# Placement of the start-up memsets for the stacked Q and K operands in the mixing stage (Pool and Vector prologues, `fixed_set`)

A Trainium2 kernel in raw Bass, reviewed for correctness before it was run.

## The reference

~~~python
import numpy as np
import jax
import jax.numpy as jnp
def _softmax(x, axis=-1):
    return jax.nn.softmax(x, axis=axis)
def _gelu(x):
    return jax.nn.gelu(x, approximate=True)
def _silu(x):
    return jax.nn.silu(x)
def _sigmoid(x):
    return jax.nn.sigmoid(x)
def _layernorm(x, axis=-1, eps=1e-05):
    m = jnp.mean(x, axis=axis, keepdims=True)
    v = jnp.var(x, axis=axis, keepdims=True)
    return (x - m) / jnp.sqrt(v + eps)
def _scatter_add(tgt, idx, src, axis=0):
    return tgt.at[idx].add(src)
def _segment_sum(src, seg, n):
    return jax.ops.segment_sum(src, seg, n)
kernel_name = 'mk_decoder_postln_d1_seqx_r4_0be323'
def setup_inputs(seed: int=0):
    np.random.seed(seed)
    _w = jnp.asarray
    def _rec_inputs():
        import jax
        import jax.numpy as jnp
        _rk = jax.random.key(seed)
        x = -0.0002928 + 1 * jax.random.normal(jax.random.fold_in(_rk, 1), (16, 256, 256), jnp.float32)
        _lenS = 256 - jax.random.randint(jax.random.fold_in(_rk, 7), (16,), 0, max(1, 256 // 4) + 1, jnp.int32)
        _lenS2 = 256 - jax.random.randint(jax.random.fold_in(_rk, 8), (16,), 0, max(1, 256 // 4) + 1, jnp.int32)
        _ctx_1024P = jax.random.normal(jax.random.fold_in(_rk, 11), (16, 16, 256), jnp.float32)
        _ctx_1024c = jax.random.dirichlet(jax.random.fold_in(_rk, 511), 0.3 * jnp.ones((16,), jnp.float32), (16, 256))
        _ctx_1024t = jnp.einsum('bsk,bkd->bsd', _ctx_1024c, _ctx_1024P)
        _ctx_1024t = _ctx_1024t * jax.lax.rsqrt(jnp.mean(jnp.square(_ctx_1024t)) + 1e-12) * 0.953939
        ctx_1024 = -1.39393e-06 + 0.999914 * (_ctx_1024t + 0.3 * jax.random.normal(jax.random.fold_in(_rk, 611), (16, 256, 256), jnp.float32))
        return (x, ctx_1024)
    x, ctx_1024 = _rec_inputs()
    def _L0_attn_setup():
        import jax, jax.numpy as jnp
        import numpy as np
        STATE_DIM = 256
        INPUT_DIM = 256
        OUTPUT_DIM = 256
        BATCH = 8
        SEQ = 512
        key = jax.random.key(seed)
        k_x, k_a, k_b, k_w, k_bias = jax.random.split(key, 5)
        x = jax.random.normal(k_x, (BATCH, SEQ, INPUT_DIM), dtype=jnp.float32)
        A = jax.random.uniform(k_a, (STATE_DIM,), dtype=jnp.float32, minval=0.0, maxval=0.99)
        B = jax.random.normal(k_b, (STATE_DIM, INPUT_DIM), dtype=jnp.float32) / np.sqrt(INPUT_DIM)
        W = jax.random.normal(k_w, (OUTPUT_DIM, STATE_DIM), dtype=jnp.float32) / np.sqrt(STATE_DIM)
        b = jax.random.normal(k_bias, (OUTPUT_DIM,), dtype=jnp.float32) * 0.01
        return {'x': x, 'A': A, 'B': B, 'W': W, 'b': b}
    _L0_attn_all = _L0_attn_setup()
    _L0_attn_in = {k: v for k, v in _L0_attn_all.items() if k in ('A', 'B', 'W', 'b')}
    del _L0_attn_all
    def _L0_xattn_setup():
        import jax, jax.numpy as jnp
        import numpy as np
        H = 16
        D_MODEL = 256
        D_K = D_MODEL // H
        WINDOW = 50
        ROPE_BASE = 10000.0
        def _rope_tables(seq_len, dim, dtype):
            inv_freq = 1.0 / ROPE_BASE ** (jnp.arange(0, dim, 2, dtype=jnp.float32) / dim)
            t = jnp.arange(seq_len, dtype=jnp.float32)
            freqs = t[:, None] * inv_freq[None, :]
            emb = jnp.concatenate([freqs, freqs], axis=-1)
            return (jnp.cos(emb).astype(dtype), jnp.sin(emb).astype(dtype))
        def _rotate_half(x):
            d = x.shape[-1] // 2
            return jnp.concatenate([-x[..., d:], x[..., :d]], axis=-1)
        key = jax.random.key(seed)
        ks = jax.random.split(key, 11)
        B, S = (2, 512)
        scale = 1.0 / np.sqrt(D_MODEL)
        inp = {'query': jax.random.normal(ks[0], (B, S, D_MODEL), jnp.float32), 'key': jax.random.normal(ks[1], (B, S, D_MODEL), jnp.float32), 'value': jax.random.normal(ks[2], (B, S, D_MODEL), jnp.float32), 'Wq': jax.random.normal(ks[3], (D_MODEL, D_MODEL), jnp.float32) * scale, 'bq': jnp.zeros((D_MODEL,), jnp.float32), 'Wk': jax.random.normal(ks[4], (D_MODEL, D_MODEL), jnp.float32) * scale, 'bk': jnp.zeros((D_MODEL,), jnp.float32), 'Wv': jax.random.normal(ks[5], (D_MODEL, D_MODEL), jnp.float32) * scale, 'bv': jnp.zeros((D_MODEL,), jnp.float32), 'Wo': jax.random.normal(ks[6], (D_MODEL, D_MODEL), jnp.float32) * scale, 'bo': jnp.zeros((D_MODEL,), jnp.float32)}
        return inp
    _L0_xattn_all = _L0_xattn_setup()
    _L0_xattn_in = {k: v for k, v in _L0_xattn_all.items() if k in ('Wq', 'bq', 'Wk', 'bk', 'Wv', 'bv', 'Wo', 'bo')}
    del _L0_xattn_all
    def _L0_ffn_setup():
        import jax, jax.numpy as jnp
        import numpy as np
        import math
        B, S, D = (4, 512, 256)
        E, DFF = (16, 512)
        CAP_FACTOR = 2.0
        ROUTER_HIDDEN = 128
        CAPACITY = int(math.ceil(S * CAP_FACTOR / E))
        key = jax.random.key(seed)
        ks = jax.random.split(key, 6)
        def uinit(k, shape, fan_in):
            bound = math.sqrt(3.0) * math.sqrt(1.0 / 3.0) / math.sqrt(fan_in)
            return jax.random.uniform(k, shape, jnp.float32, -bound, bound)
        return {'hidden_states': jax.random.normal(ks[0], (B, S, D), jnp.float32), 'router_w1': jax.random.normal(ks[1], (D, ROUTER_HIDDEN), jnp.float32) / math.sqrt(D), 'router_w2': jax.random.normal(ks[2], (ROUTER_HIDDEN, E), jnp.float32) / math.sqrt(ROUTER_HIDDEN), 'w1': uinit(ks[3], (E, D, DFF), D), 'w2': uinit(ks[4], (E, D, DFF), D), 'w3': uinit(ks[5], (E, DFF, D), DFF)}
    _L0_ffn_all = _L0_ffn_setup()
    _L0_ffn_in = {k: v for k, v in _L0_ffn_all.items() if k in ('router_w1', 'router_w2', 'w1', 'w2', 'w3')}
    del _L0_ffn_all
    return {'x': x, 'ctx_1024': ctx_1024, 'L0_attn_A': _L0_attn_in['A'], 'L0_attn_B': _L0_attn_in['B'], 'L0_attn_W': _L0_attn_in['W'], 'L0_attn_b': _L0_attn_in['b'], 'L0_xattn_Wq': _L0_xattn_in['Wq'], 'L0_xattn_bq': _L0_xattn_in['bq'], 'L0_xattn_Wk': _L0_xattn_in['Wk'], 'L0_xattn_bk': _L0_xattn_in['bk'], 'L0_xattn_Wv': _L0_xattn_in['Wv'], 'L0_xattn_bv': _L0_xattn_in['bv'], 'L0_xattn_Wo': _L0_xattn_in['Wo'], 'L0_xattn_bo': _L0_xattn_in['bo'], 'L0_ffn_router_w1': _L0_ffn_in['router_w1'], 'L0_ffn_router_w2': _L0_ffn_in['router_w2'], 'L0_ffn_w1': _L0_ffn_in['w1'], 'L0_ffn_w2': _L0_ffn_in['w2'], 'L0_ffn_w3': _L0_ffn_in['w3']}
def reference(x, ctx_1024, L0_attn_A, L0_attn_B, L0_attn_W, L0_attn_b, L0_xattn_Wq, L0_xattn_bq, L0_xattn_Wk, L0_xattn_bk, L0_xattn_Wv, L0_xattn_bv, L0_xattn_Wo, L0_xattn_bo, L0_ffn_router_w1, L0_ffn_router_w2, L0_ffn_w1, L0_ffn_w2, L0_ffn_w3):
    import jax
    import jax.numpy as jnp
    def _L0_attn_ref(x, A, B, W, b):
        import jax, jax.numpy as jnp
        import numpy as np
        STATE_DIM = 256
        INPUT_DIM = 256
        OUTPUT_DIM = 256
        BATCH = 8
        SEQ = 512
        u = jnp.einsum('bld,nd->bln', x, B)
        aa = jnp.broadcast_to(A, u.shape)
        def combine(c1, c2):
            a1, b1 = c1
            a2, b2 = c2
            return (a1 * a2, a2 * b1 + b2)
        _, h = jax.lax.associative_scan(combine, (aa, u), axis=1)
        return jnp.einsum('bln,on->blo', h, W) + b
    def _L0_xattn_ref(query, key, value, Wq, bq, Wk, bk, Wv, bv, Wo, bo):
        import jax, jax.numpy as jnp
        import numpy as np
        H = 16
        D_MODEL = 256
        D_K = D_MODEL // H
        WINDOW = 50
        ROPE_BASE = 10000.0
        def _rope_tables(seq_len, dim, dtype):
            inv_freq = 1.0 / ROPE_BASE ** (jnp.arange(0, dim, 2, dtype=jnp.float32) / dim)
            t = jnp.arange(seq_len, dtype=jnp.float32)
            freqs = t[:, None] * inv_freq[None, :]
            emb = jnp.concatenate([freqs, freqs], axis=-1)
            return (jnp.cos(emb).astype(dtype), jnp.sin(emb).astype(dtype))
        def _rotate_half(x):
            d = x.shape[-1] // 2
            return jnp.concatenate([-x[..., d:], x[..., :d]], axis=-1)
        B, S, _ = query.shape
        def proj(x, W, b):
            return (x @ W.T + b).reshape(B, S, H, D_K).transpose(0, 2, 1, 3)
        q = proj(query, Wq, bq)
        k = proj(key, Wk, bk)
        v = proj(value, Wv, bv)
        cos, sin = _rope_tables(S, D_K, q.dtype)
        q = q * cos + _rotate_half(q) * sin
        k = k * cos + _rotate_half(k) * sin
        scores = jnp.einsum('bhqd,bhkd->bhqk', q, k) / np.sqrt(D_K)
        idx = jnp.arange(S)
        dist = jnp.abs(idx[None, :] - idx[:, None])
        scores = jnp.where(dist <= WINDOW, scores, jnp.asarray(-1000000000.0, scores.dtype))
        p = jax.nn.softmax(scores, axis=-1)
        out = jnp.einsum('bhqk,bhkd->bhqd', p, v)
        out = out.transpose(0, 2, 1, 3).reshape(B, S, D_MODEL)
        return out @ Wo.T + bo
    def _L0_ffn_ref(hidden_states, router_w1, router_w2, w1, w2, w3):
        import jax, jax.numpy as jnp
        import numpy as np
        import math
        B, S, D = (4, 512, 256)
        E, DFF = (16, 512)
        CAP_FACTOR = 2.0
        ROUTER_HIDDEN = 128
        CAPACITY = int(math.ceil(S * CAP_FACTOR / E))
        b, s, d = hidden_states.shape
        e = w1.shape[0]
        cap = CAPACITY
        router_logits = jax.nn.silu(hidden_states @ router_w1) @ router_w2
        expert_probs = jax.nn.softmax(router_logits.transpose(0, 2, 1), axis=-1)
        expert_weights, token_indices = jax.lax.top_k(expert_probs, cap)
        expert_weights = expert_weights / (expert_weights.sum(-1, keepdims=True) + 1e-09)
        expert_inputs = jax.vmap(lambda h, i: h[i])(hidden_states, token_indices)
        gate = jax.nn.silu(jnp.einsum('becd,edf->becf', expert_inputs, w1))
        value = jnp.einsum('becd,edf->becf', expert_inputs, w2)
        expert_out = jnp.einsum('becf,efd->becd', gate * value, w3)
        weighted = expert_out * expert_weights[..., None]
        def combine(idx, vals):
            return jnp.zeros((s, d), vals.dtype).at[idx.reshape(-1)].add(vals.reshape(-1, d))
        output = jax.vmap(combine)(token_indices, weighted)
        return output
    x = _layernorm(x + _L0_attn_ref(x, L0_attn_A, L0_attn_B, L0_attn_W, L0_attn_b), axis=-1)
    x = _layernorm(x + _L0_xattn_ref(x, ctx_1024, ctx_1024, L0_xattn_Wq, L0_xattn_bq, L0_xattn_Wk, L0_xattn_bk, L0_xattn_Wv, L0_xattn_bv, L0_xattn_Wo, L0_xattn_bo), axis=-1)
    x = _layernorm(x + _L0_ffn_ref(x, L0_ffn_router_w1, L0_ffn_router_w2, L0_ffn_w1, L0_ffn_w2, L0_ffn_w3), axis=-1)
    return x
_drawn_inputs = setup_inputs
def setup_inputs(seed=0):
    import zlib
    import numpy as np
    out = dict(_drawn_inputs(seed))
    spreads = {'L0_xattn_bq': (0.0, 0.403),
     'L0_xattn_bk': (0.0, 0.8),
     'L0_xattn_bv': (0.0, 0.1),
     'L0_xattn_bo': (0.0, 0.1)}
    factors = {'L0_attn_b': 8.0,
     'L0_ffn_router_w1': 8.0,
     'L0_ffn_router_w2': 8.0,
     'L0_ffn_w1': 8.0,
     'L0_ffn_w2': 8.0,
     'L0_ffn_w3': 8.0}
    for name, (base, spread) in spreads.items():
        noise = np.random.default_rng([zlib.crc32(name.encode()), seed]).standard_normal(out[name].shape)
        drawn = base * np.exp(spread * noise) if base else spread * noise
        out[name] = jnp.asarray(drawn.astype(out[name].dtype))
    for name, factor in factors.items():
        out[name] = (out[name] * factor).astype(out[name].dtype)
    return out
~~~

## The kernel before

This version failed with a data race:

~~~text
RaceCondition: Serialization hazard (Pool instruction with Q7 core 6 writing SBUF partitions 96-111 then Pool instruction with Q7 core 0 writing SBUF partitions 96-111): the earlier instruction is Pool instruction #7 and engine Pool is only synchronized with Pool instructions through #4 when the current instruction issues; two Q7 cores both reading, or both writing, the same 16 SBUF partitions at the same time can corrupt data and hang the Pool engine (seen on trn2 hardware). Make the Pool engine wait for the earlier instruction's completion before it issues the current one.
Earlier instruction:
I-560 :  PL TensorTensor wait:S[const_b_mix]>=16 out=[dt.float32@xb_set:[[512, 128], [1, 512]]] in=[dt.float32@xin0_set:[[512, 128], [1, 512]], dt.float32@b_mix_set:[[256, 128], [0, 2], [1, 256]]] op=AluOpType.add  update:S[xb_ready]++1
Current instruction:
I-561 :  PL Memset out=[dt.float32@k_stack0_set+196608:[[2048, 32], [1, 2048]]] mode=Const constant=1065353216  update:S[fixed_set]++1
~~~

Parts that the change does not touch are left out, as marked.

~~~python
from contextlib import ExitStack
import concourse.bass as bass
from concourse import mybir
F32 = mybir.dt.float32
F32R = mybir.dt.float32r
U32 = mybir.dt.uint32
BF16 = mybir.dt.bfloat16
ALU = mybir.AluOpType
ACT = mybir.ActivationFunctionType
AX = mybir.AxisListType
P = 128
NB = 16
S = 256
D = 256
KT = D // P
TT = S // P
NH = 16
DH = D // NH
HG = 4
NG = NH // HG
WINDOW = 50
SPAN = P + WINDOW
FIRST = P - WINDOW
LAG = 10
HID = 128
NE = 16
CAP = 64
FF = 512
FT = FF // P
NC2 = NB // 2
EPS = 1e-5
MASKED = -4e9
BIG = 3e38
class Iter:
# ... lines 35 to 42 left out
    def batch(self, d):
        return not self.fixed or 0 <= self.i + d < NB
    def at_least(self, n):
        return not self.fixed or self.i >= n
def counts(value):
    return not isinstance(value, int) or value > 0
def estimate_deviation(act, var, log, guess, chain, before, ready):
    act.activation(log, var, ACT.Ln, bias=EPS).then_inc(chain, 1)
# ... lines 51 to 63 left out
def mixing(nc, dram, keep):
    with ExitStack() as ctx:
        def sb(name, *shape, dt=F32):
            return ctx.enter_context(nc.sbuf_tensor(name, [P, *shape], dt))
        def ps(name):
            return ctx.enter_context(nc.psum_tensor(name, [P, 512], F32))
        def sem(name):
            return ctx.enter_context(nc.semaphore(name))
# ... lines 72 to 97 left out
        STACK = 3 * DH
        TOP = 2 * STACK
        q_stack = [sb(f"q_stack{n}", 2, NH // 2, S, dt=F32R) for n in range(2)]
        k_stack = [sb(f"k_stack{n}", NH // 2, S, dt=F32R) for n in range(2)]
        vp = [sb(f"vp{n}", TT, NH, 2 * DH) for n in range(2)]
        scored = sb("scored", TT, SPAN)
# ... lines 104 to 122 left out
        c_in = [sem(f"c_in{n}") for n in range(2)]
        fixed_set = sem("fixed_set")
        ORDER = (("X", "Q", "U", "OX"), ("K", "O", "Y", "V", "R"))
        ready, freed = ({n: sem(f"{what}_{n}") for names in ORDER for n in names} for what in ("ready", "freed"))
        FREED_EARLY = {"OX": 1, "R": 1}
# ... lines 128 to 144 left out
        FIXED = 4 + 2 + NG
        PARTS = (("high", "high", "low"), ("high", "low", "high"))
        STACK_DMAS = 2 * 3
        block = ctx.enter_context(nc.Block())
        DELAY = {"U": -2, "Y": -2, "X": -1, "K": -1, "Q": -1, "V": -1, "O": 2, "OX": 2, "R": 2}
# ... lines 150 to 155 left out
        def earlier(it, name):
            names = ORDER[0] if name in ORDER[0] else ORDER[1]
            n = names.index(name)
            for back in range(1, len(names) + 1):
                other, before = names[(n - back) % len(names)], int(back > n)
                if not it.fixed or 0 <= it.i - before - DELAY[other] < NB:
                    return other, before
            return None, 0
# ... lines 164 to 168 left out
        def _(sp):
# ... lines 170 to 180 left out
            sp.dma_start(sin[:], dram["sin"]).then_inc(const_in["rope"], 16)
            sp.dma_start(wq[:], weight("WqT")).then_inc(const_in["wq"], 16)
            load_x(1, 1)
            sp.dma_start(wv[:], weight("WvT")).then_inc(const_in["wv"], 16)
            sp.wait_ge(wo_zeroed, 1)
            for q in range(HG):
                sp.dma_start(wo[32 * q:32 * q + DH, :, :], wo_rows[q]).then_inc(const_in["wo"], 16)
            sp.dma_start(wo[DH:DH + 1, 0, :], dram["bo"].partition_broadcast(1)).then_inc(const_in["wo"], 16)
            sp.dma_start(rw1[:], weight("rw1")).then_inc(const_in["rw1"], 16)
            sp.wait_ge(fixed_set, FIXED)
            def met():
                sp.sem_inc(sp_met, 1)
            def maxima(it, g):
                if has(it, g):
                    sp.wait_ge(nmax_kept, it.lin(NG, g + 1))
                    met()
                    par = (it.r + (g < 0)) % 2
                    f = 2 * (g % NG)
                    for a in range(2):
                        sp.dma_start(q_stack[par][TOP:TOP + 1, a, f:f + 2, :].bitcast(F32),
                                     nmaxT[g % 2][HG * a:HG * a + HG, :].bitcast(F32)).then_inc(nmax_in, 16)
            def stack(it, which):
                par = (it.r + 1) % 2
                if it.at_least(1):
                    sp.wait_ge(scoreT_ready, it.lin(NH, 0))
                for kind, part, landed in (("high", high, high_ready), ("low", low, low_ready)):
                    sp.wait_ge(landed[which], it.lin(1, 2))
                    met()
                    for c in range(3):
                        if PARTS[which][c] == kind:
                            for a in range(2):
                                rows = slice(STACK * a + DH * c, STACK * a + DH * c + DH)
                                dst = q_stack[par][rows, a] if which else k_stack[par][rows]
                                src = part[which][64 * a:64 * a + 64].rearrange("p f s -> p (f s)")
                                sp.dma_start(dst.rearrange("d (k f) s -> d k (f s)", f=KT).bitcast(F32),
                                             src.bitcast(F32)).then_inc(stacked[which], 16)
            def step(it):
                maxima(it, -1)
                if it.batch(2):
                    if it.at_least(0):
                        sp.wait_ge(ready["V"], uses(it, "V", 1))
                        met()
                        sp.wait_ge(xb_ready, it.lin(1, 1))
                        met()
                        load_x(it.r % 2, it.lin(1, 2))
                    load_c(it.r % 2, it.lin(1, 2))
                maxima(it, 0)
                if there(it, "K"):
                    stack(it, 0)
                maxima(it, 1)
                if there(it, "Q"):
                    stack(it, 1)
                if there(it, "O"):
                    sp.wait_ge(x2_ready, it.lin(1, -1))
                    sp.wait_ge(ready["OX"], uses(it, "OX"))
                    met()
                    sp.dma_start(dram["x2"][bass.ds(it.lin(S, -2 * S), S), :].rearrange("(t p) d -> p t d", p=P),
                                 x2cur[:]).then_inc(x2_kept, 16)
                maxima(it, 2)
            for i in (-1, 0, 1):
                step(Iter(0, i, 4))
            with sp.Fori(0, 3) as j:
                for r in (2, 3, 4, 5):
                    step(Iter(j, r, 4))
            for i in (14, 15, 16, 17):
                step(Iter(0, i, 4))
            sp.wait_ge(x2_kept, 16 * NB + 1)
        @block.gpsimd
        def _(pool):
            nc.gpsimd.memset(wo[:], 0.0).then_inc(wo_zeroed, 1)
            def met():
                pool.sem_inc(pool_met, 1)
            def rotate(it, which):
                pool.wait_ge(freed["KQ"[which]], uses(it, "KQ"[which]))
                nc.gpsimd.tensor_tensor(rope[:], raw[which][:], cos[:].unsqueeze(1).to_broadcast([P, KT, S]),
                                        ALU.mult).then_inc(rope_chain, 1)
                pool.wait_ge(rope_chain, it.lin(2, 3 + which))
                pool.wait_ge(rot_ready[which], it.lin(1, 2))
                nc.gpsimd.tensor_tensor(raw[which][:], rope[:], rot[which][:], ALU.add).then_inc(turned[which], 1)
            def lower(it, which):
                pool.wait_ge(high_ready[which], it.lin(1, 2))
                nc.gpsimd.tensor_tensor(low[which][:], raw[which][:], high[which][:].bitcast(F32),
                                        ALU.subtract).then_inc(low_ready[which], 1)
            def inverse_deviation(it, n):
                pool.wait_ge(guess_ready[n], uses(it, n))
                refine_deviation(pool, met, mv[n][:, :, 1], guess[n][:], newton[n][:], rstd[n][:],
                                 newton_chain[n], it.lin(3, -3 * DELAY[n]), rstd_ready[n])
            def inverse_sums(it, g):
                b = g % 2
                pool.wait_ge(rough_ready, it.lin(NG, g + 1))
                nc.gpsimd.tensor_tensor(inverse[b][:], sums[b][:], rough[b][:], ALU.mult).then_inc(inverse_chain, 1)
                pool.wait_ge(inverse_chain, it.lin(2 * NG, 2 * g + 1))
                met()
                nc.gpsimd.tensor_scalar(inverse[b][:], inverse[b][:], -1.0, 2.0, ALU.mult, ALU.add).then_inc(inverse_chain, 1)
                pool.wait_ge(inverse_chain, it.lin(2 * NG, 2 * g + 2))
                nc.gpsimd.tensor_tensor(inverse[b][:], inverse[b][:], rough[b][:], ALU.mult).then_inc(inverse_ready, 1)
            def step(it):
                behind = it.batch(-1)
                if behind:
                    inverse_sums(it, -4)
                if there(it, "K"):
                    if not it.at_least(0):
                        pool.wait_ge(const_in["rope"], 32)
                    rotate(it, 0)
                if behind:
                    inverse_sums(it, -3)
                if there(it, "Q"):
                    lower(it, 0)
                    rotate(it, 1)
                if there(it, "O"):
                    inverse_deviation(it, "O")
                if behind:
                    inverse_sums(it, -2)
                if there(it, "Q"):
                    lower(it, 1)
                if there(it, "U"):
                    par = it.r % 2
                    pool.wait_ge(x_in[par], it.pairs(32, 2))
                    if not it.at_least(-1):
                        pool.wait_ge(const_in["b_mix"], 16)
                    else:
                        pool.wait_ge(x1_ready, it.lin(1, 2))
                    nc.gpsimd.tensor_tensor(xb[:], xin[par][:], b_mix[:].unsqueeze(1).to_broadcast([P, TT, D]),
                                            ALU.add).then_inc(xb_ready, 1)
                    if not it.at_least(-1):
                        for n in range(2):
                            nc.gpsimd.memset(k_stack[n][TOP:P].bitcast(F32), 1.0).then_inc(fixed_set, 1)
                            nc.gpsimd.memset(q_stack[n][:].bitcast(F32), 0.0).then_inc(fixed_set, 1)
                if there(it, "Y"):
                    inverse_deviation(it, "Y")
                if behind:
                    inverse_sums(it, -1)
            for i in (-2, -1, 0, 1):
                step(Iter(0, i, 4))
            with pool.Fori(0, 3) as j:
                for r in (2, 3, 4, 5):
                    step(Iter(j, r, 4))
            for i in (14, 15, 16, 17):
                step(Iter(0, i, 4))
        @block.tensor
        def _(pe):
            def first_use(it, name, const, n=1):
                if it.fixed and it.i == DELAY[name]:
                    pe.wait_ge(const_in[const], 16 * n)
            def begin(it, name):
                other, before = earlier(it, name)
                if other is not None:
                    pe.wait_ge(freed[other], uses(it, other, before) + FREED_EARLY.get(other, 0))
                return bank(name)
            def heads(it, t):
                if it.batch(0):
                    par = it.r % 2
                    if counts(it.lin(NH, t - 1)):
                        pe.wait_ge(scored_ready, it.lin(NH, t - 1))
                    if t == 0:
                        for s in stacked:
                            pe.wait_ge(s, it.lin(16 * STACK_DMAS, 16 * STACK_DMAS))
                    for q in range(TT):
                        mm = nc.tensor.matmul(score[t % 2][:, q * SPAN:(q + 1) * SPAN],
                                              q_stack[par][0:TOP, t % 2, t // 2, q * P:(q + 1) * P],
                                              k_stack[par][0:TOP, t // 2, q * FIRST:q * FIRST + SPAN], start=True, stop=True)
                    mm.then_inc(score_ready, 1)
            def turn_maxima(it, t):
                g = group(t, 5)
                if has(it, g):
                    pe.wait_ge(scored_ready, it.lin(NH, HG * (g + 1)))
                    if counts(it.lin(NG, g - 3)):
                        pe.wait_ge(attnT_ready, it.lin(NG, g - 3))
                    nc.tensor.transpose(attn[g % 2][0:32, S:S + P], nmax[g % NG][:], ident[:]).then_inc(nmax_turned, 1)
            def turned_heads(it, t):
                u = t - LAG
                if has(it, u):
                    par = (it.r + (u < 0)) % 2
                    g, v = u // HG, u % NH
                    if counts(it.lin(NH, u - 1)):
                        pe.wait_ge(probs_ready, it.lin(NH, u - 1))
                    if u % HG == 0:
                        pe.wait_ge(nmax_in, it.lin(32 * NG, 32 * (g + 1)))
                    f, k = v // 2, v % 2
                    out = scoreT[v % 2][:, 0:2 * SPAN]
                    nc.tensor.matmul(out, ident_bf[:], band_bf[:, k, :].unsqueeze(1).to_broadcast([P, 2, SPAN]),
                                     start=True, stop=False)
                    nc.tensor.matmul(out, k_stack[par][0:TOP + 1, f, k * P:(k + 1) * P],
                                     q_stack[par][0:TOP + 1, :, f, k * FIRST:k * FIRST + SPAN],
                                     start=False, stop=True).then_inc(scoreT_ready, 1)
            def gather(it, t):
                g = group(t, 15)
                if has(it, g):
                    vpar = (it.r + (g < 0)) % 2
                    pe.wait_ge(probs_ready, it.lin(NH, HG * (g + 1)))
                    pe.wait_ge(freed["V"], it.lin(1, 1 if g >= 0 else 0))
                    if has(it, g + 3):
                        pe.wait_ge(nmax_kept, it.lin(NG, g + 3))
                    else:
                        pe.wait_ge(attnT_ready, it.lin(NG, g - 1))
                    for k in range(TT):
                        for q in range(HG):
                            mm = nc.tensor.matmul(attn[g % 2][32 * q:32 * q + 32, k * FIRST:k * FIRST + SPAN],
# ... lines 379 to 463 left out
        def _(act):
# ... lines 465 to 488 left out
                if has(it, g):
                    act.wait_ge(nmax_turned, it.lin(NG, g + 1))
                    if counts(it.lin(32 * NG, 32 * (g - 1))):
                        act.wait_ge(nmax_in, it.lin(32 * NG, 32 * (g - 1)))
                    nc.scalar.copy(nmaxT[g % 2][0:2 * HG, :], attn[g % 2][0:2 * HG, S:S + P]).then_inc(nmax_kept, 1)
            def invert_sums(it, t):
                g = group(t, 17)
                if has(it, g):
                    act.wait_ge(sums_ready, it.lin(NG, g + 1))
                    nc.scalar.activation(sums_log[:], sums[g % 2][:], ACT.Ln).then_inc(sums_log_ready, 1)
                    act.wait_ge(sums_log_ready, it.lin(NG, g + 1))
                    nc.scalar.activation(rough[g % 2][:], sums_log[:], ACT.Exp, scale=-1.0).then_inc(rough_ready, 1)
            def estimate(it, n):
                act.wait_ge(ln_chain[n], it.lin(2, 2 - 2 * DELAY[n]))
                estimate_deviation(act, mv[n][:, :, 1], log[n][:], guess[n][:], log_chain[n], it.lin(1, -DELAY[n]), guess_ready[n])
            def biased(it, which):
                name, bias = "KQ"[which], (bk, bq)[which]
                act.wait_ge(ready[name], uses(it, name))
                if it.at_least(0):
                    act.wait_ge(low_ready[which], it.lin(1, 1))
                for k in range(KT):
                    a = nc.scalar.activation(raw[which][:, k, :], bank(name)[:, k * S:(k + 1) * S],
                                             ACT.Identity, bias=bias[:, k:k + 1])
                a.then_inc(freed[name], 1)
            def heighten(it, which):
                act.wait_ge(turned[which], it.lin(1, 2))
                if it.at_least(0):
                    act.wait_ge(stacked[which], it.lin(16 * STACK_DMAS, 16 * STACK_DMAS))
                nc.scalar.copy(high[which][:], raw[which][:]).then_inc(high_ready[which], 1)
            def columns(it, name, out):
                act.wait_ge(ready[name], uses(it, name))
                nc.scalar.copy(out[:].rearrange("p k s -> p (k s)"), bank(name)[:]).then_inc(freed[name], 1)
            def step(it):
                fill = it.fixed and it.i == -1
                for t in range(NH):
                    exponentials(it, t)
                    if t in (2, 6, 10, 14):
                        keep_maxima(it, t)
                    if t == (1 if fill else 2) and there(it, "K"):
                        biased(it, 0)
                    if t == 1 and there(it, "X"):
                        columns(it, "X", x1T)
                    if t in (1, 5, 9, 13):
                        invert_sums(it, t)
                    if t == 4 and there(it, "Q"):
                        biased(it, 1)
                    if t == 6 and there(it, "K"):
                        heighten(it, 0)
                    if t == 8 and there(it, "O"):
                        estimate(it, "O")
                    if t == 10 and there(it, "Q"):
                        heighten(it, 1)
                    if t == 13 and there(it, "OX"):
                        columns(it, "OX", x2T)
                    if t == 14 and there(it, "Y"):
                        estimate(it, "Y")
                    if t == 15 and there(it, "R"):
                        act.wait_ge(ready["R"], uses(it, "R"))
                        nc.scalar.copy(r1[:, bass.ds(it.lin(S, -2 * S), S)], bank("R")[:, 0:S]).then_inc(freed["R"], 1)
            for i in (-2, -1, 0, 1):
                step(Iter(0, i, 4))
            with act.Fori(0, 3) as j:
                for r in (2, 3, 4, 5):
                    step(Iter(j, r, 4))
            for i in (14, 15, 16, 17):
                step(Iter(0, i, 4))
        @block.vector
        def _(dve):
            for n in range(2):
                nc.vector.memset(vp[n][:], 1.0).then_inc(fixed_set, 1)
            for n in range(NG):
                nc.vector.memset(nmax[n][:], 0.0).then_inc(fixed_set, 1)
            dve.wait_ge(const_in["columns"], 48)
            def met():
                dve.sem_inc(dve_met, 1)
            turn = [d ^ 4 for d in range(32)]
            sums_from = [DH + d % DH for d in range(32)]
            def maxima(it, t):
                if it.batch(0):
                    g = t // HG
                    if it.fixed and it.i == 0 and t == 0:
                        dve.wait_ge(fixed_set, FIXED)
                    dve.wait_ge(score_ready, it.lin(NH, t + 1))
                    if t % HG == 0 and it.at_least(1):
                        dve.wait_ge(nmax_turned, it.lin(NG, g - 3))
                    met()
                    for q in range(TT):
                        col = HG * (t % 2) + 2 * (t // 2 % 2) + q
                        op = nc.vector.tensor_tensor_reduce(
                            scored[:, q, :], score[t % 2][:, q * SPAN:(q + 1) * SPAN], band[:, q, :],
                            -1.0, BIG, ALU.add, ALU.min, nmax[g][:, col:col + 1])
                    op.then_inc(scored_ready, 1)
            def statistics(it, n, added):
                dve.wait_ge(ready[n], uses(it, n))
                nc.vector.tensor_tensor(pre[n][:].rearrange("p t d -> p (t d)"), bank(n)[:],
                                        added[:].rearrange("p t d -> p (t d)"), ALU.add).then_inc(freed[n], 1)
                dve.wait_ge(freed[n], uses(it, n))
                for t in range(TT):
                    op = nc.vector.bn_stats(stats[n][:, t, :], pre[n][:, t, :])
                op.then_inc(ln_chain[n], 1)
                dve.wait_ge(ln_chain[n], it.lin(2, 1 - 2 * DELAY[n]))
                met()
                for t in range(TT):
                    op = nc.vector.bn_aggr(mv[n][:, t, :], stats[n][:, t, :])
                op.then_inc(ln_chain[n], 1)
            def normalise(it, n, out, done):
                dve.wait_ge(rstd_ready[n], uses(it, n))
                for t in range(TT):
                    op = nc.vector.tensor_scalar(out[:, t, :], pre[n][:, t, :], mv[n][:, t, 0:1], rstd[n][:, t:t + 1],
                                                 ALU.subtract, ALU.mult)
                op.then_inc(done, 1)
            def rotated(it, which):
                dve.wait_ge(freed["KQ"[which]], uses(it, "KQ"[which]))
                met()
                nc.vector.stream_shuffle(rot[which][:].rearrange("p k s -> p (k s)"),
                                         raw[which][:].rearrange("p k s -> p (k s)"), turn).then_inc(rot_chain[which], 1)
                dve.wait_ge(rot_chain[which], it.lin(1, 2))
                if not which and not it.at_least(0):
                    dve.wait_ge(const_in["rope"], 32)
                nc.vector.tensor_tensor(rot[which][:], rot[which][:], sin[:].unsqueeze(1).to_broadcast([P, KT, S]),
                                        ALU.mult).then_inc(rot_ready[which], 1)
            def step(it):
                for t in range(NH):
                    maxima(it, t)
                    if t % 4 == 0 and it.batch(-1):
                        g = group(t, 16)
                        dve.wait_ge(attn_ready, it.lin(NG, g + 1))
                        met()
                        nc.vector.stream_shuffle(sums[g % 2][:], attn[g % 2][:, 0:S], sums_from).then_inc(sums_ready, 1)
                    if t % 4 == 3 and it.batch(-1):
                        g = group(t, 19)
                        dve.wait_ge(inverse_ready, it.lin(NG, g + 1))
                        nc.vector.tensor_tensor(attnT[(it.r + 1) % 2][:, g % NG, :], attn[g % 2][:, 0:S], inverse[g % 2][:],
                                                ALU.mult).then_inc(attnT_ready, 1)
                    if t == 3 and there(it, "K"):
                        rotated(it, 0)
                    if t == 5 and there(it, "Q"):
                        rotated(it, 1)
                    if t == 6 and there(it, "O"):
                        statistics(it, "O", x1[(it.r - 2) % 4])
                    if t == 9 and there(it, "U"):
# ... lines 630 to 645 left out
                    if t == 14 and there(it, "V"):
                        dve.wait_ge(ready["V"], uses(it, "V"))
                        if it.at_least(1):
                            dve.wait_ge(attn_ready, it.lin(NG, 0))
                        if not it.at_least(0):
                            dve.wait_ge(const_in["bv"], 16)
                            dve.wait_ge(fixed_set, FIXED)
                        for k in range(TT):
                            op = nc.vector.tensor_tensor(vp[(it.r + 1) % 2][:, k, :, 0:DH],
# ... lines 655 to 666 left out
def routing(nc, dram, keep):
    G = NB * NE // P
    GB = NB // G
    with ExitStack() as ctx:
        def sb(name, *shape, dt=F32):
            return ctx.enter_context(nc.sbuf_tensor(name, [P, *shape], dt))
        def sem(name):
            return ctx.enter_context(nc.semaphore(name))
# ... lines 675 to 686 left out
        logits = [ctx.enter_context(nc.psum_tensor(f"logits{g}", [P, 512], F32)) for g in range(G)]
        turned = [ctx.enter_context(nc.psum_tensor(f"turnedr{n}", [P, 512], F32)) for n in range(2 * G)]
# ... lines 689 to 694 left out
        def _(sp):
# ... lines 696 to 700 left out
            sp.wait_ge(acc_set, 16 * NC2)
        @block.gpsimd
        def _(pool):
            nc.gpsimd.memset(rw2_placed[:], 0.0).then_inc(zeroed, 1)
            pool.wait_ge(zeroed, 1)
            pool.wait_ge(rw2_in, 48)
            for c in range(GB):
                op = nc.gpsimd.tensor_copy(rw2_placed[:, c, c * NE:(c + 1) * NE], rw2[:])
            op.then_inc(placed, 1)
        @block.scalar
# ... lines 711 to 783 left out
def experts(nc, dram, keep):
    CB = NC2 // 2
    W = CB * P
    with ExitStack() as ctx:
        def sb(name, *shape, dt=F32):
            return ctx.enter_context(nc.sbuf_tensor(name, [P, *shape], dt))
        def ps(name):
            return ctx.enter_context(nc.psum_tensor(name, [P, 512], F32))
        def sem(name):
            return ctx.enter_context(nc.semaphore(name))
        ident, row_of, slot_of, weight_of = keep["ident"], keep["row_of"], keep["slot_of"], keep["weight_of"]
        SHAPES = ((KT, FF), (KT, FF), (FT, D))
# ... lines 796 to 808 left out
        NT = 2 * TT
# ... lines 810 to 837 left out
        def _(sp):
            def load(it):
                if it.at_least(1):
                    sp.wait_ge(w_lo_ready, it.lin(3, 0))
                for n, name in enumerate(("w1", "w2", "w3")):
# ... lines 843 to 852 left out
            sp.wait_ge(out_done, 16 * NC2)
        @block.gpsimd
        def _(pool):
            def gather(it, h):
                par = it.r % 2
                if it.at_least(1):
                    pool.wait_ge(rows_turned, it.lin(2 * KT, (h - 1) * KT))
                    pool.sem_inc(pool_met, 1)
                for m in range(CB):
                    c = CB * h + m
                    nc.gpsimd.indirect_dma_start(
                        rows[:, c, :], None, dram["x2"],
                        bass.IndirectOffsetOnAxis(ap=rows_now[par][:, c:c + 1], axis=0)).then_inc(rows_in[h], 16)
            def take(it, now, source, taken):
                now = now[it.r % 2]
                nc.gpsimd.tensor_copy(now[:], source[:, bass.ds(it.i, 1), :].rearrange("p o c -> p (o c)")).then_inc(taken, 1)
                pool.wait_ge(taken, it.lin(1, 1))
                pool.sem_inc(pool_met, 1)
            def scatter(it, h):
                for m in range(CB):
                    c = CB * h + m
                    if it.at_least(1):
                        pool.wait_ge(added[c], it.lin(16, 0))
                    pool.wait_ge(y_scaled, it.lin(2 * CB, CB * h + m + 1))
                    pool.sem_inc(pool_met, 1)
                    nc.gpsimd.indirect_dma_start(
                        dram["acc"][c], bass.IndirectOffsetOnAxis(ap=slots_now[it.r % 2][:, c:c + 1], axis=0),
                        y[m][:], None, compute_op=ALU.add).then_inc(added[c], 16)
            def expert(it):
                more = not it.fixed or it.i < NE - 1
                nxt = Iter(it.j, it.r + 1)
                if more:
                    if it.at_least(1):
                        pool.wait_ge(rows_turned, it.lin(2 * KT, 0))
                    take(nxt, rows_now, row_of, rows_taken)
                    gather(nxt, 0)
                if it.at_least(1):
                    scatter(Iter(it.j, it.r - 1), 1)
                if more:
# ... lines 892 to 904 left out
        def _(pe):
# ... lines 906 to 912 left out
            def turn(it, h):
                pe.wait_ge(rows_in[h], it.lin(16 * CB, 16 * CB))
                for k in range(KT):
                    if it.at_least(1) or h:
                        pe.wait_ge(xT_lo_ready, it.lin(2 * KT, (h - 1) * KT + k + 1))
                    for m in range(CB):
# ... lines 919 to 921 left out
            def up(it, h):
# ... lines 923 to 926 left out
                for f in range(FT):
                    if it.at_least(1) or h or f >= 2:
                        pe.wait_ge(gate_ready, it.lin(2 * FT, FT * h + f - 1))
                        pe.wait_ge(hidden_ready, it.lin(2 * FT, FT * h + f - 1))
# ... lines 931 to 935 left out
            def down(it, h):
# ... lines 937 to 940 left out
                for m in range(CB):
                    if it.at_least(1) or h or m >= 2:
                        pe.wait_ge(y_scaled, it.lin(2 * CB, CB * h + m - 1))
                    cols = slice(m * P, (m + 1) * P)
# ... lines 945 to 947 left out
            def expert(it):
                up(it, 0)
                turn(it, 1)
                if it.at_least(1):
                    down(Iter(it.j, it.r - 1), 1)
                up(it, 1)
                if not it.fixed or it.i < NE - 1:
                    turn(Iter(it.j, it.r + 1), 0)
                down(it, 0)
# ... lines 957 to 960 left out
        def _(act):
            def split_weights(it):
                par = it.r % 2
                act.wait_ge(raw_in, it.lin(48, 48))
                if it.at_least(2):
                    act.wait_ge(y_ready, it.lin(2 * CB, -2 * CB))
                for n in range(3):
                    nc.scalar.copy(w_hi[par][n][:], raw[n][:]).then_inc(w_hi_ready, 1)
            def columns(it, h):
                if it.at_least(1):
                    act.wait_ge(product_ready, it.lin(2 * FT, FT * (h - 1)))
                for k in range(KT):
                    act.wait_ge(rows_turned, it.lin(2 * KT, h * KT + k + 1))
                    nc.scalar.copy(xT_hi[h][:, k, :], turn_bank[k][:]).then_inc(xT_hi_ready, 1)
            def h_high(it, h, f):
                act.wait_ge(hidden_ready, it.lin(2 * FT, FT * h + f + 1))
                if f == 0 and it.at_least(1):
                    act.wait_ge(y_ready, it.lin(2 * CB, CB * (h - 1)))
                nc.scalar.copy(h_hi[h][:, f, :], hidden[f % 2][:]).then_inc(h_hi_ready, 1)
            def weigh(it, h):
                for m in range(CB):
                    act.wait_ge(y_ready, it.lin(2 * CB, CB * h + m + 1))
                    if h:
                        act.wait_ge(added[m], it.lin(16, 16))
                    elif it.at_least(1):
                        act.wait_ge(added[CB + m], it.lin(16, 0))
                    nc.scalar.activation(y[m][:], y_bank[m % 2][:, 0:D], ACT.Copy,
                                         scale=weight_of[:, bass.ds(it.i, 1), CB * h + m]).then_inc(y_scaled, 1)
            def gates(it, h):
                for f in range(FT):
                    act.wait_ge(product_ready, it.lin(2 * FT, FT * h + f + 1))
                    if it.at_least(1) or h or f >= 2:
                        act.wait_ge(hidden_ready, it.lin(2 * FT, FT * h + f - 1))
                    nc.scalar.activation(gate[f % 2][:], gate_bank[f % 2][:], ACT.Silu).then_inc(gate_ready, 1)
# ... lines 995 to 997 left out
            def expert(it):
                gates(it, 0)
                columns(it, 1)
                if it.at_least(1):
                    weigh(Iter(it.j, it.r - 1), 1)
                more = not it.fixed or it.i < NE - 1
                if more:
                    split_weights(Iter(it.j, it.r + 1))
# ... lines 1006 to 1019 left out
        def _(dve):
# ... lines 1021 to 1034 left out
            def multiply(it, h):
                for f in range(FT):
                    dve.wait_ge(gate_ready, it.lin(2 * FT, FT * h + f + 1))
                    if it.at_least(1) or h or f >= 2:
                        dve.wait_ge(h_lo_ready, it.lin(2 * FT, FT * h + f - 1))
                    nc.vector.tensor_tensor(hidden[f % 2][:], gate[f % 2][:], value_bank[f % 2][:],
# ... lines 1041 to 1044 left out
            def expert(it):
                multiply(it, 0)
                columns(it, 1)
                more = not it.fixed or it.i < NE - 1
                if more:
                    split_weights(Iter(it.j, it.r + 1))
# ... lines 1051 to 1074 left out
def program(nc, dram):
    with ExitStack() as ctx:
        def sb(name, *shape):
            return ctx.enter_context(nc.sbuf_tensor(name, [P, *shape], F32))
        keep = {"ident": sb("ident", P)}
        with nc.sbuf_tensor("r1", [P, NB * S], F32) as r1:
            keep["r1"] = r1
            mixing(nc, dram, keep)
            with ExitStack() as later:
                for name, dt in (("row_of", U32), ("slot_of", U32), ("weight_of", F32)):
                    keep[name] = later.enter_context(nc.sbuf_tensor(name, [P, NE, NC2], dt))
                routing(nc, dram, keep)
                experts(nc, dram, keep)
def kernel(**inputs):
# ... lines 1089 to 1118 left out
    dram = {k: nc.dram_tensor(f"in_{k}", v.shape, F32, kind="ExternalInput").ap() for k, v in arrays.items()}
    dram["x2"] = nc.dram_tensor("x2_rows", (NB * S, D), F32, kind="Internal").ap()
    dram["acc"] = [nc.dram_tensor(f"acc_rows{c}", (2 * S, D), F32, kind="Internal").ap() for c in range(NC2)]
    dram["out"] = nc.dram_tensor("out_0", (NB, S, D), F32, kind="ExternalOutput").ap()
# ... lines 1123 to 1126 left out
~~~

## The change

The mixing stage needs constant rows in place before its pipeline starts: zeros in the block-diagonal `q_stack` buffers and ones from row `TOP` upward in `k_stack`, where the row of negated maxima is multiplied in. The change puts the full-height `q_stack` memsets at the head of the Pool program, right after the `wo` memset. The 32-partition `k_stack` memsets move to the Vector engine's prologue. Every Pool instruction in the stage then covers all 128 partitions, so each Q7 core keeps to its own 16, and the first residual add is no longer followed by memsets.

~~~diff
--- before.py
+++ after.py
@@ -247,8 +247,10 @@
             sp.wait_ge(x2_kept, 16 * NB + 1)
         @block.gpsimd
         def _(pool):
             nc.gpsimd.memset(wo[:], 0.0).then_inc(wo_zeroed, 1)
+            for n in range(2):
+                nc.gpsimd.memset(q_stack[n][:].bitcast(F32), 0.0).then_inc(fixed_set, 1)
             def met():
                 pool.sem_inc(pool_met, 1)
             def rotate(it, which):
                 pool.wait_ge(freed["KQ"[which]], uses(it, "KQ"[which]))
@@ -301,12 +303,8 @@
                     else:
                         pool.wait_ge(x1_ready, it.lin(1, 2))
                     nc.gpsimd.tensor_tensor(xb[:], xin[par][:], b_mix[:].unsqueeze(1).to_broadcast([P, TT, D]),
                                             ALU.add).then_inc(xb_ready, 1)
-                    if not it.at_least(-1):
-                        for n in range(2):
-                            nc.gpsimd.memset(k_stack[n][TOP:P].bitcast(F32), 1.0).then_inc(fixed_set, 1)
-                            nc.gpsimd.memset(q_stack[n][:].bitcast(F32), 0.0).then_inc(fixed_set, 1)
                 if there(it, "Y"):
                     inverse_deviation(it, "Y")
                 if behind:
                     inverse_sums(it, -1)
@@ -555,8 +553,9 @@
         @block.vector
         def _(dve):
             for n in range(2):
                 nc.vector.memset(vp[n][:], 1.0).then_inc(fixed_set, 1)
+                nc.vector.memset(k_stack[n][TOP:P].bitcast(F32), 1.0).then_inc(fixed_set, 1)
             for n in range(NG):
                 nc.vector.memset(nmax[n][:], 0.0).then_inc(fixed_set, 1)
             dve.wait_ge(const_in["columns"], 48)
             def met():
~~~

## The check

The check is the build for the chip, then a run in the instruction-level simulator with its race detector on. The run must end, and the outputs must be finite and agree with the reference within bounds. The ways it can end:

A. it passes
B. a data race: two accesses to the same memory (SBUF, PSUM or DRAM) that nothing orders, a PSUM bank conflict among them
C. a semaphore race: a wait that different increments can meet, or an increment or clear that is not ordered with a wait and can change what the wait sees
D. deadlock or hang: instructions wait on each other for ever, whether the build finds the cycle, the simulator stops, or the run times out
E. NaN or inf turns up in an output or on the way
F. wrong values: finite, but they differ from the reference by more than the check allows
G. a read of memory that was never written or still holds another tile's data, or an access out of bounds
H. the build refuses the kernel: no space, an operand or instruction that the hardware rules do not allow, or a check of the builder such as low-precision accumulation
I. the chip stops the program with an error

## The review, before the run

**The reported hazard.** The tool message shows the Pool memset on 32 partitions from 96 being served by core 0, while the preceding full-height add has core 6 on 96-111. The GPSIMD reference in the Trainium skill says consecutive Pool instructions are no barrier between the Q7 cores. After the change, the Pool writes in the prologue are `wo[:]`, `q_stack[0][:]` and `q_stack[1][:]`. All three start at partition 0 and span 128, so core k stays on 16k to 16k+15. The next Pool instruction, the `xb[:]` add, has the same span. The other visible Pool operands in mixing (`rope`, `raw`, `low`, `inverse`, `mv[n][:, :, 1]`) are also full height. Routing's `rw2_placed` and the `take` copies are full height too. No partial-partition Pool compute instruction remains in view.

**`fixed_set` count.** `FIXED = 4 + 2 + NG` is 10. Pool now gives 2 (`q_stack`). Vector gives 2 (`vp`), 2 (`k_stack`) and 4 (`nmax`), which is 8. The total is 10, each increment happens once and outside any loop. Every visible wait asks for `FIXED`, so no subset of increments can meet it, and it cannot starve.

**`q_stack` order.** The Pool memset covers rows 0-127. Later writers are the SP DMAs in `stack` and `maxima`, issued only after `sp.wait_ge(fixed_set, FIXED)`. PE reads after `stacked` or `nmax_in`, which those DMAs raise. The zero off-diagonal blocks are therefore ordered before `heads` through SP.

**`k_stack` order.** The Vector memset touches rows 96-127 and the stack DMAs touch rows 0-95, so they do not overlap. `turned_heads` reads `0:TOP + 1`, row 96 included. That read follows `heads`, which waits on `stacked`, and the `stacked` DMAs follow SP's `fixed_set` wait. The Vector write is ordered before it by the same chain.

**Deadlock.** The moved Pool memsets wait for nothing. They formerly stood behind `x_in` and `const_in["b_mix"]`, so the start-up graph loses edges. The Vector memsets stand before `dve.wait_ge(const_in["columns"], 48)` and also wait for nothing. `wo_zeroed` is still raised by the first Pool instruction, so SP's wait before the `wo` rows is met as before.

**Build rules.** A Vector memset at start partition 96 over 32 partitions is aligned to a quadrant. The destination is SBUF, viewed as F32 by the same `.bitcast(F32)` that built before. A memset has no tensor inputs, so the Vector engine page's hang clause about two SBUF inputs in different quadrants does not apply. No buffer is added, so space is unchanged.

**Values.** The constants are unchanged: 1.0 and 0.0 over the same slices. Rows 97-127 are still initialised and are outside both matmul slices.

**Neighbouring counts.** `nmaxT` reuse waits for `32 * (g - 1)`, which with two DMAs of 16 per group means group g-2 has landed. The maxima layout agrees: column `HG * (t % 2) + 2 * (t // 2 % 2) + q` gives four rows of 128 per `a`, which fill `f:f + 2` by 256.

**Least trust.** The earlier version stopped almost at its start, so it proved nothing about later trips. The tightest place there is `nmax_in`. PE waits for `32 * (g + 1)`, and ACT's reuse wait alone would let the DMAs of groups g and g+1 be in flight together. Ordering then depends on ACT's `exponentials(it, t)` running before `keep_maxima` and waiting for the group's first `scoreT_ready`; that body is not shown. The final `16 * NB + 1` wait on `x2_kept` likewise needs one increment in unseen lines. The change touches neither.

Chances: A 0.77, B 0.08, C 0.04, D 0.03, E 0.01, F 0.03, G 0.02, H 0.01, I 0.01.

Forecast: A.

## The result

The version failed with a data race.

~~~text
RaceCondition: Single-core race (core 0)
WRITE(scored) without proper synchronization with prior op WRITE(scored) which is DVE instruction #35, but this WRITE is only synchronized with DVE instructions through #34.
Prior Instruction I-4457 : DVE TENSOR_TENSOR_REDUCE_ADD_MIN out=[dt.float32@scored_set:[[356, 128], [1, 178]], dt.float32@nmax0_set:[[32, 128], [1, 1]]] in=[dt.float32@score0_set:[[512, 128], [1, 178]], dt.float32@band_set:[[356, 128], [1, 178]], 300000000000000000000000000000000000000, -1] isa_opcode=174 verify=True op_name=TENSOR_TENSOR_REDUCE_ADD_MIN rd1_en=True subdim=0 shape=CustomDveShape.TTSS imm2=0.0 row=1 perf_max=0 stateful=False 
Current Instruction I-4461 : DVE TENSOR_TENSOR_REDUCE_ADD_MIN out=[dt.float32@scored_set:[[356, 128], [1, 178]], dt.float32@nmax0_set+4:[[32, 128], [1, 1]]] in=[dt.float32@score1_set:[[512, 128], [1, 178]], dt.float32@band_set:[[356, 128], [1, 178]], 300000000000000000000000000000000000000, -1] isa_opcode=174 verify=True op_name=TENSOR_TENSOR_REDUCE_ADD_MIN rd1_en=True subdim=0 shape=CustomDveShape.TTSS imm2=0.0 row=1 perf_max=0 stateful=False 
~~~

## The repair

A later version passed the same check. Against the failing version:

~~~diff
--- before.py
+++ after.py
@@ -94,19 +94,19 @@
         raw = [sb("raw_k", KT, S), sb("raw_q", KT, S)]
         rot = [sb("rot_k", KT, S), sb("rot_q", KT, S)]
         rope = sb("rope", KT, S)
         high, low = ([sb(f"{name}_{x}", KT, S, dt=F32R) for x in "kq"] for name in ("high", "low"))
         STACK = 3 * DH
         TOP = 2 * STACK
         q_stack = [sb(f"q_stack{n}", 2, NH // 2, S, dt=F32R) for n in range(2)]
         k_stack = [sb(f"k_stack{n}", NH // 2, S, dt=F32R) for n in range(2)]
         vp = [sb(f"vp{n}", TT, NH, 2 * DH) for n in range(2)]
-        scored = sb("scored", TT, SPAN)
+        scored = [sb(f"scored{n}", TT, SPAN) for n in range(2)]
         nmax = [sb(f"nmax{n}", 32) for n in range(NG)]
         nmaxT = [sb(f"nmaxT{n}", P, dt=F32R) for n in range(2)]
         probsT = [sb(f"probsT{n}", HG, 2, SPAN) for n in range(2)]
         sums = [sb(f"sums{n}", S) for n in range(2)]
         sums_log = sb("sums_log", S)
         rough = [sb(f"rough{n}", S) for n in range(2)]
         inverse = [sb(f"inverse{n}", S) for n in range(2)]
         attnT = [sb(f"attnT{n}", NG, S) for n in range(2)]
         x2cur = sb("x2cur", TT, D)
@@ -361,19 +361,19 @@
                     nc.tensor.matmul(out, k_stack[par][0:TOP + 1, f, k * P:(k + 1) * P],
                                      q_stack[par][0:TOP + 1, :, f, k * FIRST:k * FIRST + SPAN],
                                      start=False, stop=True).then_inc(scoreT_ready, 1)
             def gather(it, t):
                 g = group(t, 15)
                 if has(it, g):
                     vpar = (it.r + (g < 0)) % 2
                     pe.wait_ge(probs_ready, it.lin(NH, HG * (g + 1)))
                     pe.wait_ge(freed["V"], it.lin(1, 1 if g >= 0 else 0))
-                    if has(it, g + 3):
+                    if has(it, g + 2):
                         pe.wait_ge(nmax_kept, it.lin(NG, g + 3))
                     else:
                         pe.wait_ge(attnT_ready, it.lin(NG, g - 1))
                     for k in range(TT):
                         for q in range(HG):
                             mm = nc.tensor.matmul(attn[g % 2][32 * q:32 * q + 32, k * FIRST:k * FIRST + SPAN],
                                                   vp[vpar][:, k, HG * (g % NG) + q, :],
                                                   probsT[g % 2][:, 2 * (q // 2) + k, q % 2, :],
                                                   start=(k == 0), stop=(k == TT - 1), skip_group_check=True)
@@ -568,19 +568,19 @@
                     if it.fixed and it.i == 0 and t == 0:
                         dve.wait_ge(fixed_set, FIXED)
                     dve.wait_ge(score_ready, it.lin(NH, t + 1))
                     if t % HG == 0 and it.at_least(1):
                         dve.wait_ge(nmax_turned, it.lin(NG, g - 3))
                     met()
                     for q in range(TT):
                         col = HG * (t % 2) + 2 * (t // 2 % 2) + q
                         op = nc.vector.tensor_tensor_reduce(
-                            scored[:, q, :], score[t % 2][:, q * SPAN:(q + 1) * SPAN], band[:, q, :],
+                            scored[t % 2][:, q, :], score[t % 2][:, q * SPAN:(q + 1) * SPAN], band[:, q, :],
                             -1.0, BIG, ALU.add, ALU.min, nmax[g][:, col:col + 1])
                     op.then_inc(scored_ready, 1)
             def statistics(it, n, added):
                 dve.wait_ge(ready[n], uses(it, n))
                 nc.vector.tensor_tensor(pre[n][:].rearrange("p t d -> p (t d)"), bank(n)[:],
                                         added[:].rearrange("p t d -> p (t d)"), ALU.add).then_inc(freed[n], 1)
                 dve.wait_ge(freed[n], uses(it, n))
                 for t in range(TT):
                     op = nc.vector.bn_stats(stats[n][:, t, :], pre[n][:, t, :])
~~~

## Which parts matter

Each of these was run through the same check:

- only the part of the repair at lines 370 to 370 (from `if has(it, g + 3):`) of the failing version: failed with a data race, as before
- only the part of the repair at lines 577 to 577 (from `scored[:, q, :], score[t % 2][:, q * SPAN:(q + 1) * SPAN], band[:, q, `) of the failing version: was refused by the build ("IndexError: too many indices for AP: access pattern is 2-dimensional, but 3 were indexed /   line 553, in mixing: @block.vector /   line 660, in _: step(Iter(0, i, 4))")
- the repair without its part at lines 103 to 103 (from `scored = sb("scored", TT, SPAN)`) of the failing version: was refused by the build ("IndexError: too many indices for AP: access pattern is 2-dimensional, but 3 were indexed /   line 553, in mixing: @block.vector /   line 660, in _: step(Iter(0, i, 4))")
- the repair without its part at lines 370 to 370 (from `if has(it, g + 3):`) of the failing version: failed with a data race ("PsumBankConflict: PSUM bank conflict (core 0): Activation READ(attn1) and the earlier PE WRITE(attn1) both use PSUM bank 7, partitions 0-31, and nothing orders them: the earlier instruction is PE instruction #2149 and engine Activation is only synchronized with PE instructions through #2142. Two engines may not access one 2048-byte PSUM bank within the same 32-partition quadrant at the same time, reads included and whether or not their bytes overlap (here partitions 0-31 on PE and 0-7 on Activation): the bank is one single-ported RAM per partition and th")

## Why

**What the message names.** Both instructions are the `tensor_tensor_reduce` in `maxima`. The first writes `scored` at offset 0 and `nmax0` at column 0, reading `score0`. With `col = HG * (t % 2) + 2 * (t // 2 % 2) + q`, that is t = 0, q = 0. The second writes the same `scored` bytes and `nmax0` at column 4, reading `score1`, which is t = 1, q = 0. If the tool numbers DVE instructions from the start of the program, this is batch 0: the eight memsets and the 32 reductions of batch 0 would put any later batch past #35.

**Why nothing orders them.** `scored = sb("scored", TT, SPAN)` is one buffer, and every head writes both halves of it. The score banks, `score[t % 2]`, are two. For t = 1 the only wait in `maxima` is `dve.wait_ge(score_ready, it.lin(NH, t + 1))`. PE raises that semaphore after `pe.wait_ge(scored_ready, it.lin(NH, t - 1))`, which covers heads up to t - 2.

So when DVE starts head t, it knows through PE that head t - 2 has finished. That chain says nothing of head t - 1. `met()` is an increment and orders nothing. In batch 0, `heads` for t = 1 does not wait on `scored_ready` at all, because `counts(0)` is false. The prior write is DVE instruction #35 and DVE is synchronised only through #34. The two-deep handshake protects the score banks but not a one-deep `scored`.

**Relation to the change.** The moved memsets do not cause this. The same `maxima` and `heads` lines stand in the version before, which stopped at the Pool hazard. The passing version keeps the moved memsets.

**The repair of `scored`.** Lines 103 and 577 make it two buffers chosen by `t % 2`. The latest head that shares a buffer with head t is now head t - 2, whose completion PE waited for. This is a real order, not a silenced check. The two lines need each other. Line 577 without line 103 gives the `IndexError`, since `scored[t % 2]` on a single tensor leaves a two-dimensional pattern. Line 103 without line 577 was not run, but `scored[:, q, :]` would then index a Python list with a tuple.

**The second fault.** Line 370 alone still fails with the data race as before. The repair without line 370 fails with `PsumBankConflict` on `attn1`: ACT reads partitions 0-7 while an earlier PE write is unordered with it. The read fits `keep_maxima`, which copies `attn[g % 2][0:2 * HG, S:S + P]`.

In `gather`, the wait `nmax_kept >= it.lin(NG, g + 3)` covers groups up to g + 2, whose maxima share the bank with g. The guard asked `has(it, g + 3)`. Where g + 2 is the last group of all, that is false, and PE takes the `attnT_ready` wait instead, which says nothing of ACT's copy.

The body of `has` is left out. If it means that the group's batch exists, this happens for one gather: g = -3 in step 16, which is group 1 of batch 15, in `attn[1]`. Group 3 of that batch is g = -1. With `has(it, g + 2)` the wait asks for 64, which is 16 batches of 4 groups. The bank in the message agrees.

**What decides.** All three lines are needed. Lines 103 and 577 remove the reported race, and line 370 removes a separate one behind it. The evidence does not show which wait brought DVE up to #34.

## On a chip

For `scored`, no harm is shown: no printed line reads it, both writes sit in one engine's in-order queue, and the passing repair changed no other use of it. The conflict behind it could do harm: the Trainium skill's PSUM page measures `PSUM_COLLISION`, with wrong data for the reader, when PE writes and ACT reads one bank and quadrant at once. Whether the two would meet in time on a chip was not run.

## The review in hindsight

The review worked through the change well, and the Pool hazard did go away, but it forecast A. What it missed stands beside a step that was right, in "Neighbouring counts": "The maxima layout agrees: column `HG * (t % 2) + 2 * (t // 2 % 2) + q`". It checked the accumulator output of that `tensor_tensor_reduce` and passed over its main output, `scored[:, q, :]`, in the same call. It did not ask what orders successive DVE writes to that output.

Three printed lines would have shown the race: the single `scored` allocation, the `score[t % 2]` operand, and `pe.wait_ge(scored_ready, it.lin(NH, t - 1))`, which lets head t run with only head t - 2 known done.

The review rightly said that the earlier version "proved nothing about later trips", yet kept 0.08 for B and closed with "The change touches neither". An untouched line that no run had reached deserved the same walk as a changed one. Its place of least trust, `nmax_in`, was not the fault. The `has(it, g + 3)` guard beside `it.lin(NG, g + 3)` was printed too, although `has` itself was not.

## What to carry to other kernels

When a version stopped early, its repair exposes code that no run has reached, so walk the unchanged lines too. For every buffer in a pipelined loop, compare its number of copies with how far back the handshake proves completion: a two-deep handshake by itself leaves a single scratch output of the Vector engine unordered, even with no other engine writing it and nobody reading it. Where a guard chooses between two waits, check at the end of the pipeline that it tests the same last item that the wait's count covers.
